# A change to a kernel

A Trainium2 kernel in raw Bass. Each change is traced through the code before it is run; then its result is given, and at the end why.

## The inputs

From the reference program:

~~~python
kernel_name = 'mk_vit_tower_cls_d1_tok_img1024_r4_6b4f64'
~~~

The reference program's inputs, by name, type and shape:

~~~text
x: float32 [16, 3, 96, 96]
cls_tok: float32 [1, 1, 256]
L0_tok_W: float32 [256, 768]
L0_tok_b: float32 [256]
L0_tok_cls_token: float32 [1, 1, 256]
L0_tok_pos_embedding: float32 [1, 37, 256]
L0_attn_wq: float32 [256, 256]
L0_attn_wk: float32 [256, 256]
L0_attn_wv: float32 [256, 256]
L0_attn_wo: float32 [256, 256]
L0_ffn_W1: float32 [1024, 256]
L0_ffn_b1: float32 [1024]
L0_ffn_W2: float32 [256, 1024]
L0_ffn_b2: float32 [256]
L0_ffn_scale: float32 []
~~~

## The kernel

This version passes the check below. Parts that the changes do not touch are left out, as marked.

~~~python
from contextlib import ExitStack
import numpy as np
import concourse.bass as bass
from concourse import mybir
F32 = mybir.dt.float32
F32R = mybir.dt.float32r
ALU = mybir.AluOpType
ACT = mybir.ActivationFunctionType
P = 128
B, CH, IMG, PATCH = 16, 3, 96, 16
NPATCH = (IMG // PATCH) ** 2
S = NPATCH + 2
D = 256
KD = CH * PATCH * PATCH
HID = 1024
EPS = 1e-5
KC, DC, HC = KD // P, D // P, HID // P
HALVES = 2
HB = B // HALVES
HT = HB * S
GROUP_IMAGES = (3, 3, 2)
GH = len(GROUP_IMAGES)
NG = HALVES * GH
GT = max(GROUP_IMAGES) * S
BLOCKS = (P, P, HT - 2 * P)
RANK = 4
PIECES = 3
PK = KC // PIECES
NROWS = 3 + 1 + NPATCH
LO_ROWS = 64
BANK = 512
WARM = 10
OFF_BLOCK = 1e30
C_ID = 0
C_ATT = C_ID + P
C_PM = C_ATT + 3
C_GM = C_PM + HB
C_IM = C_GM + HB
C_SE = C_IM + RANK
C_SP = C_SE + 1
C_IND = C_SP + 1
NCONST = C_IND + GT
# ... lines 43 to 61 left out
def images_of(g):
    return sum(GROUP_IMAGES[:g % GH]), GROUP_IMAGES[g % GH]
def span(g):
    b0, nb = images_of(g)
    return slice(b0 * S, (b0 + nb) * S), nb * S
def build(nc, x_t, w_t, rows, consts, wq, wk, wv_t, wo_t, w1_t, w2_t, b1_t, b2_t, scale, out_t):
    ctx = ExitStack()
    with ctx:
        def sb(name, shape, dt=F32):
            return ctx.enter_context(nc.sbuf_tensor(name, shape, dt))
        def sem(name):
            return ctx.enter_context(nc.semaphore(name))
        scratch = nc.dram_tensor("scratch", [B, D, S], F32, kind="Internal").ap()
# ... lines 75 to 97 left out
        warm = sb("warm", [1, 2])
        warm_in = sb("warm_in", [P, P])
        expo = sb("expo", [GT, 1])
        h = sb("h", [GT, NG, D])
        xn = sb("xn", [GT, NG, D])
# ... lines 103 to 118 left out
        h2 = sb("h2", [GT, NG, D])
        h2T = xT
        x2T = w[:, :, :].rearrange("p k d -> p (k d)")[:, 0:HALVES * DC * HT].rearrange(
            "p (h c t) -> p h c t", h=HALVES, c=DC)
        x2_hi = sb("x2_hi", [P, HALVES, DC, HT], F32R)
        x2_lo = sb("x2_lo", [P, HALVES, DC, HT], F32R)
# ... lines 125 to 127 left out
        ev_raw = sb("ev_raw", [P, D])
        ev_hi = sb("ev_hi", [P, D], F32R)
        ev = sb("ev", [P, HALVES, D], F32R)
        e4 = sb("e4", [P, HALVES, D])
        gm = sb("gm", [P, HALVES, HT])
        even1 = sb("even1", [P, DC, P])
        odd1 = sb("odd1", [P, DC, P])
        even2 = sb("even2", [P, HALVES, DC, P])
        odd2 = sb("odd2", [P, HALVES, DC, RANK * HB])
        outT = tT
        xr_flat = xr[:, :, :, :].rearrange("p h k t -> p (h k t)")
        xh_flat = x_hi[:, :, :, :].rearrange("p h k t -> p (h k t)")
        o2 = [flat[:, HC * HT:HC * HT + len(BLOCKS) * D].rearrange("p (o d) -> p o d", d=D)
# ... lines 141 to 144 left out
        bank = [ctx.enter_context(nc.psum_tensor(f"bank{i}", [P, BANK], F32)) for i in range(8)]
        def tok_bank(g):
            return bank[g % GH]
        def xT_bank(half, c):
            return bank[((3, 4), (1, 2))[half][c]]
        def t_bank(half, c):
            return bank[((5, 6), (3, 4))[half][c]]
        def v_bank(g):
            return bank[(7, 0, 6, 5, 0, 7)[g]]
        def score_bank(g):
            return bank[(3, 4, 5, 1, 2, 6)[g]]
        pT_bank = score_bank
        def oT_bank(g):
            return bank[(7, 0, 6, 5, 3, 4)[g]]
        def o2T_bank(half, c):
            return bank[((3, 4), (2, 6))[half][c]]
        def y_bank(g):
            return bank[(0, 7, 5, 2, 6, 0)[g]]
        def hid_bank(k):
            return bank[(1, 3, 4, 5)[k % 4]]
        def x2T_bank(half, c):
            return bank[((2, 6), (0, 7))[half][c]]
        end_bank = (bank[2], bank[6])
        even_bank, odd_bank = bank[0], bank[7]
# ... lines 169 to 173 left out
        ld_w1, ld_w2, ld_vec = sem("ld_hid_w"), sem("ld_out_w"), sem("ld_vec")
# ... lines 175 to 180 left out
        pe_tok, pe_amat, pe_xT, pe_T, pe_v, pe_s, pe_pT, pe_oT, pe_o2T, pe_y = (
            sem(n) for n in ("pe_tok", "pe_amat", "pe_xT", "pe_T", "pe_v", "pe_s", "pe_pT", "pe_oT", "pe_o2T", "pe_y"))
        pe_x2T, pe_h2T, pe_p, pe_ev, pe_e4, pe_f1, pe_g, pe_out, pe_f2 = (
            sem(n) for n in ("pe_x2T", "pe_h2T", "pe_p", "pe_ev", "pe_e4", "pe_f1", "pe_g", "pe_out", "pe_f2"))
        h_ready, var_ready, rstd_ready, xn_ready, amat_ready, xT_first, xT_second, tT_ready, v_ready = (
            sem(n) for n in ("h_ready", "var_ready", "rstd_ready", "xn_ready", "amat_ready", "xT_first", "xT_second",
                             "tT_ready", "v_ready"))
        sc_ready, exp_ready, pr_ready, pT_ready, oT_ready, o2T_ready, h2_ready = (
            sem(n) for n in ("sc_ready", "exp_ready", "pr_ready", "pT_ready", "oT_ready", "o2T_ready", "h2_ready"))
        x2T_first, x2T_second, x2hi_first, x2hi_second, x2lo_ready, h2T_ready, phi_ready, pm_ready, ev_ready, odd1_ready, even1_ready, even2_ready, odd2_ready, e4_ready, gelu_ready, gs_ready, gm_ready, out_ready = (
            sem(n) for n in ("x2T_first", "x2T_second", "x2hi_first", "x2hi_second", "x2lo_ready", "h2T_ready", "phi_ready", "pm_ready", "ev_ready",
                             "odd1_ready", "even1_ready", "even2_ready", "odd2_ready", "e4_ready",
                             "gelu_ready", "gs_ready", "gm_ready", "out_ready"))
        init_done, dve_chain, warm_ready = sem("init_done"), sem("dve_chain"), sem("warm_ready")
        def factors(half, first, c):
            return x2T[:, half, c, :].rearrange("p (b s) -> p s b", s=S)[:, first:first + 2 * RANK - 1:2, :]
        def inner(t):
            return t.unsqueeze(2).to_broadcast([P, RANK, 4, HB])
        def outer(t):
            return t.unsqueeze(1).to_broadcast([P, RANK, RANK, HB])
        def four(t):
            return t.rearrange("p (i r b) -> p i r b", i=RANK, b=HB)
        block = ctx.enter_context(nc.Block())
        @block.sync
        def _(sync):
# ... lines 206 to 217 left out
            for i in range(PIECES):
                k = slice(PK * i, PK * (i + 1))
                sync.dma_start(xr[:, 1, k, :], x_t[1, :, k, :]).then_inc(ld_x[PIECES + i], 16)
            sync.dma_start(wv_sb[:, :, :], wv_t).then_inc(ld_wv, 16)
            sync.dma_start(w1[:, :, :], w1_t).then_inc(ld_w1, 16)
            sync.dma_start(wo_sb[:, :, :], wo_t).then_inc(ld_wo, 16)
            sync.dma_start(w2[:, :, :], w2_t).then_inc(ld_w2, 16)
            sync.dma_start(b1_sb[:, :], b1_t).then_inc(ld_vec, 16)
            sync.dma_start(b2_sb[:, :], b2_t).then_inc(ld_vec, 16)
            sync.dma_start(scale_sb[:, :], scale.to_broadcast([P, 1])).then_inc(ld_vec, 16)
            for half in range(HALVES):
                for n, (b0, b1) in enumerate(((0, sum(GROUP_IMAGES[:2])), (sum(GROUP_IMAGES[:2]), HB))):
# ... lines 230 to 249 left out
            def powers(n):
                for i in range(GH):
                    t = span(i)[1]
                    pool.wait_ge(var_ready, GH * n + i + 1)
                    nc.gpsimd.tensor_tensor(rstd[0:t, n, i:i + 1], ve[0:t, n, i:i + 1], expo[0:t, 0:1],
                                            ALU.pow).then_inc(rstd_ready, 1)
# ... lines 256 to 269 left out
        def _(act):
            act.wait_ge(init_done, 1)
            nc.scalar.activation(warm[0:1, 0:1], expo[0:1, 0:1], ACT.Exp)
            def x_high(i):
                act.wait_ge(ld_x[i], 16)
                half, k = i // PIECES, slice(PK * (i % PIECES), PK * (i % PIECES + 1))
                nc.scalar.copy(x_hi[:, half, k, :], xr[:, half, k, :]).then_inc(xhi_done, 1)
            def w_high(i):
                for landed in (ld_w0 if i == 0 else ld_w[i:i + 1]):
                    act.wait_ge(landed, 16)
                k = slice(PK * i, PK * (i + 1))
                nc.scalar.copy(w_hi[:, k, :], w[:, k, :]).then_inc(whi_done, 1)
            def h_rows(g):
                n = span(g)[1]
                act.wait_ge(pe_tok, g + 1)
                nc.scalar.copy(h[0:n, g, :], tok_bank(g)[0:n, 0:D]).then_inc(h_ready, 1)
            def move_xT(half):
                act.wait_ge(pe_xT, DC * half + 1)
                nc.scalar.copy(xT[:, half, 0, :], xT_bank(half, 0)[:, 0:HT]).then_inc(xT_first, 1)
            def move_v(g):
                n = span(g)[1]
                act.wait_ge(pe_v, g + 1)
                nc.scalar.copy(v[0:n, g, :], v_bank(g)[0:n, 0:D]).then_inc(v_ready, 1)
            def exps(g):
                n = span(g)[1]
                act.wait_ge(sc_ready, g + 1)
                nc.scalar.activation(pr[0:n, g, 0:n], sc[0:n, g, 0:n], ACT.Exp, bias=negmax[0:n, g:g + 1],
                                     scale=-1.0, accum_out=rsum[0:n, g:g + 1]).then_inc(exp_ready, 1)
            def move_oT(g):
                b0, nb = images_of(g)
                act.wait_ge(pe_oT, g + 1)
                nc.scalar.copy(oT[:, g // GH, b0:b0 + nb, :, :], oT_bank(g)[:, 0:DC * nb * S]
                               .rearrange("p (c b q) -> p b c q", c=DC, b=nb))\
                    .then_inc(oT_ready, 1)
            def move_o2T(half, c):
                act.wait_ge(pe_o2T, DC * half + c + 1)
                nc.scalar.copy(o2T[:, half, c, :], o2T_bank(half, c)[:, 0:HT]).then_inc(o2T_ready, 1)
            def move_x2T(half):
                act.wait_ge(pe_x2T, DC * half + 1)
                nc.scalar.copy(x2_hi[:, half, 0, :], x2T_bank(half, 0)[:, 0:HT]).then_inc(x2hi_first, 1)
                nc.scalar.copy(x2T[:, half, 0, :], x2T_bank(half, 0)[:, 0:HT]).then_inc(x2T_first, 1)
            def first_factors(half):
                act.wait_ge(x2T_first, half + 1)
                act.wait_ge(x2T_second, half + 1)
                if half:
                    act.wait_ge(pe_p, half)
                    act.wait_ge(pe_ev, half)
                for c in range(DC):
                    nc.scalar.copy(four(even1[:, c, :]), inner(factors(half, 1, c))).then_inc(even1_ready, 1)
                for c in range(DC):
                    nc.scalar.copy(four(odd1[:, c, :]), inner(factors(half, 2, c))).then_inc(odd1_ready, 1)
            def move_h2T(half):
                for c in range(DC):
                    act.wait_ge(pe_h2T, DC * half + c + 1)
                    nc.scalar.copy(h2T[:, half, c, :], end_bank[c][:, 0:HT]).then_inc(h2T_ready, 1)
            def p_high(half):
                act.wait_ge(pe_p, half + 1)
                if half:
                    act.wait_ge(pm_ready, half)
                nc.scalar.copy(p_hi[:, :], odd_bank[:, 0:HT]).then_inc(phi_ready, 1)
            def gelus(half, ks):
                for k in ks:
                    act.wait_ge(pe_f1, HC * half + k + 1)
                    if half:
                        act.wait_ge(pe_g, 1)
                    nc.scalar.activation(gr[:, k, :], hid_bank(k)[:, 0:HT], ACT.Gelu,
                                         bias=b1_sb[:, k:k + 1]).then_inc(gelu_ready, 1)
            def w1_high(c):
                act.wait_ge(ld_w1, 16)
                nc.scalar.copy(w1_hi[:, c, :], w1[:, c, :]).then_inc(w1hi_done, 1)
            def w2_high(c):
                act.wait_ge(ld_w2, 16)
                k = slice(4 * c, 4 * c + 4)
                nc.scalar.copy(w2_hi[:, k, :], w2[:, k, :]).then_inc(w2hi_done, 1)
            for i in range(1, PIECES):
                w_high(i)
                x_high(i)
            w_high(0)
            for g in range(GH):
                x_high(PIECES + g)
                h_rows(g)
            act.wait_ge(pe_amat, 1)
            nc.scalar.mul(amat[:, :, :].rearrange("p c d -> p (c d)"), bank[5][:, :], -0.25).then_inc(amat_ready, 1)
            move_xT(0)
            h_rows(3)
            w1_high(0)
            w1_high(1)
            w2_high(0)
            move_v(0)
            for g in range(GH):
                exps(g)
            w2_high(1)
            h_rows(4)
            h_rows(5)
            move_v(1)
            move_oT(0)
            move_v(2)
            move_oT(1)
            move_xT(1)
            move_oT(2)
            move_v(3)
            for g in range(GH, NG):
                exps(g)
            move_v(4)
            move_v(5)
            move_o2T(0, 0)
            nc.scalar.activation(warm[0:1, 1:2], expo[0:1, 0:1], ACT.Gelu)
            for g in range(GH, NG):
                move_oT(g)
            move_x2T(0)
            first_factors(0)
            p_high(0)
            move_o2T(1, 0)
            act.wait_ge(ld_vec, 48)
            gelus(0, range(6))
            move_h2T(0)
            gelus(0, range(6, 7))
            move_h2T(1)
            gelus(0, range(7, HC))
            move_x2T(1)
            first_factors(1)
# ... lines 391 to 393 left out
        def _(dve):
            chained = [0]
            def then(instruction):
                chained[0] += 1
                instruction.then_inc(dve_chain, 1)
                dve.wait_ge(dve_chain, chained[0])
            def w_low(i):
                k = slice(PK * i, PK * (i + 1))
                for landed in (ld_w0 if i == 0 else ld_w[i:i + 1]):
                    dve.wait_ge(landed, 16)
                dve.wait_ge(whi_done, i if i else PIECES)
                nc.vector.tensor_tensor(w_lo[:, k, :], w[:, k, :], w_hi[:, k, :], ALU.subtract).then_inc(wlo_done, 1)
            def x_low(i):
                half, k = i // PIECES, slice(PK * (i % PIECES), PK * (i % PIECES + 1))
                dve.wait_ge(ld_x[i], 16)
                dve.wait_ge(xhi_done, i)
                nc.vector.tensor_tensor(x_lo[:, half, k, :], xr[:, half, k, :], x_hi[:, half, k, :],
                                        ALU.subtract).then_inc(xlo_done, 1)
            def norm_begin(n, rows_, ready, g):
                t, i = span(g)[1], g % GH
                dve.wait_ge(ready, g + 1)
                nc.vector.bn_stats(stats[0:t, n, i, :], rows_[0:t, g, :]).then_inc(dve_chain, 1)
                chained[0] += 1
                return chained[0]
            def norm_end(n, g, stats_written):
                t, i = span(g)[1], g % GH
                dve.wait_ge(dve_chain, stats_written)
                then(nc.vector.bn_aggr(mv[0:t, n, i, :], stats[0:t, n, i, :]))
                nc.vector.tensor_scalar(ve[0:t, n, i:i + 1], mv[0:t, n, i, 1:2], EPS, None, ALU.add)\
                    .then_inc(var_ready, 1)
            def norm_stats(n, rows_, ready, g):
                norm_end(n, g, norm_begin(n, rows_, ready, g))
            def norm_rows(n, rows_, g):
                t, i = span(g)[1], g % GH
                dve.wait_ge(rstd_ready, GH * n + i + 1)
                if n >= HALVES:
                    dve.wait_ge(pe_xT, DC * (n - 1))
                nc.vector.tensor_scalar(xn[0:t, g, :], rows_[0:t, g, :], mv[0:t, n, i, 0:1], rstd[0:t, n, i:i + 1],
                                        ALU.subtract, ALU.mult).then_inc(xn_ready, 1)
            def move_xT(half):
                dve.wait_ge(pe_xT, DC * half + DC)
                nc.vector.tensor_copy(xT[:, half, 1, :], xT_bank(half, 1)[:, 0:HT]).then_inc(xT_second, 1)
            def move_o2T(half, c):
                dve.wait_ge(pe_o2T, DC * half + c + 1)
                nc.vector.tensor_copy(o2T[:, half, c, :], o2T_bank(half, c)[:, 0:HT]).then_inc(o2T_ready, 1)
            def move_T(half):
                for c in range(DC):
                    dve.wait_ge(pe_T, DC * half + c + 1)
                    nc.vector.tensor_copy(tT[:, half, c, :], t_bank(half, c)[:, 0:HT]).then_inc(tT_ready, 1)
            def masked_max(g):
                nb = images_of(g)[1]
                n = nb * S
                dve.wait_ge(pe_s, g + 1)
                nc.vector.tensor_tensor_reduce(
                    out=sc[0:n, g, 0:n].rearrange("p (b k) -> p b k", k=S),
                    in0=score_bank(g)[0:n, 0:n].rearrange("p (b k) -> p b k", k=S),
                    in1=con[0:n, C_ATT:C_ATT + nb].unsqueeze(2).to_broadcast([n, nb, S]),
                    scale=1.0, scalar=3e38, op0=ALU.add, op1=ALU.min,
                    accum_out=negmax[0:n, g:g + 1]).then_inc(sc_ready, 1)
            def softmax_end(g):
                n = span(g)[1]
                dve.wait_ge(exp_ready, g + 1)
                then(nc.vector.reciprocal(rinv[0:n, g:g + 1], rsum[0:n, g:g + 1]))
                nc.vector.tensor_scalar(pr[0:n, g, 0:n], pr[0:n, g, 0:n], rinv[0:n, g:g + 1], None,
                                        ALU.mult).then_inc(pr_ready, 1)
            def move_pT(g):
                n = span(g)[1]
                dve.wait_ge(pe_pT, g + 1)
                nc.vector.tensor_copy(pT[0:n, g, 0:n], pT_bank(g)[0:n, 0:n]).then_inc(pT_ready, 1)
            def residual(g):
                n = span(g)[1]
                dve.wait_ge(pe_y, g + 1)
                nc.vector.tensor_tensor(h2[0:n, g, :], y_bank(g)[0:n, 0:D], h[0:n, g, :], ALU.add)\
                    .then_inc(h2_ready, 1)
            def second_norm(half):
                begun = None
                for g in range(GH * half, GH * (half + 1)):
                    residual(g)
                    if begun is not None:
                        norm_end(2 + half, g - 1, begun)
                    begun = norm_begin(2 + half, h2, h2_ready, g)
                    if g > GH * half:
                        norm_rows(2 + half, h2, g - 1)
                norm_end(2 + half, g, begun)
                norm_rows(2 + half, h2, g)
            def second_T(half):
                dve.wait_ge(pe_x2T, DC * half + DC)
                nc.vector.tensor_copy(x2_hi[:, half, 1, :], x2T_bank(half, 1)[:, 0:HT]).then_inc(x2hi_second, 1)
                nc.vector.tensor_copy(x2T[:, half, 1, :], x2T_bank(half, 1)[:, 0:HT]).then_inc(x2T_second, 1)
            def x2_low(half):
                for c in range(DC):
                    dve.wait_ge((x2T_first, x2T_second)[c], half + 1)
                    nc.vector.tensor_tensor(x2_lo[:, half, c, :], x2T[:, half, c, :], x2_hi[:, half, c, :],
                                            ALU.subtract).then_inc(x2lo_ready, 1)
            def factors_ready(half):
                dve.wait_ge(pe_ev, half + 1)
                then(nc.vector.tensor_scalar(ev_raw[:, :], even_bank[:, 0:D], scale_sb[:, 0:1], None, ALU.mult))
                then(nc.vector.tensor_copy(ev_hi[:, :], ev_raw[:, :]))
                nc.vector.scalar_tensor_tensor(out=ev[:, half, :], in0=ev_raw[:, :],
                                               scalar=con[:, C_SE:C_SE + 1], in1=ev_hi[:, :],
                                               op0=ALU.mult, op1=ALU.subtract).then_inc(ev_ready, 1)
            def second_even(half):
                dve.wait_ge(pe_e4, half + 1)
                for j in range(RANK):
                    rows_ = slice(32 * j, 32 * (j + 1))
                    last = nc.vector.tensor_tensor(
                        e4[rows_, half, :].rearrange("p (i o) -> p i o", i=RANK),
                        even_bank[rows_, j:D:RANK].unsqueeze(1).to_broadcast([32, RANK, D // RANK]),
                        con[rows_, C_IM:C_IM + RANK].unsqueeze(2).to_broadcast([32, RANK, D // RANK]), ALU.mult)
                last.then_inc(e4_ready, 1)
            def projection_parts(half):
                dve.wait_ge(phi_ready, half + 1)
                then(nc.vector.scalar_tensor_tensor(out=p_part[:, :], in0=odd_bank[:, 0:HT],
                                                    scalar=con[:, C_SP:C_SP + 1], in1=p_hi[:, :],
                                                    op0=ALU.mult, op1=ALU.subtract))
                nc.vector.tensor_tensor(
                    pm[:, half, :].rearrange("p (b s) -> p b s", s=S),
                    p_part[:, :].rearrange("p (b s) -> p b s", s=S),
                    con[:, C_PM:C_PM + HB].unsqueeze(2).to_broadcast([P, HB, S]), ALU.mult).then_inc(pm_ready, 1)
            def split_g(half, ks):
                for k in ks:
                    dve.wait_ge(gelu_ready, HC * half + k + 1)
                    if half:
                        dve.wait_ge(pe_out, 1)
                    then(nc.vector.tensor_copy(g_hi[:, k, :], gr[:, k, :]))
                    nc.vector.tensor_tensor(g_lo[:, k, :], gr[:, k, :], g_hi[:, k, :], ALU.subtract)\
                        .then_inc(gs_ready, 1)
# ... lines 521 to 527 left out
            def finish(half):
                for c in range(DC):
                    dve.wait_ge(pe_f2, DC * half + c + 1)
                    dve.wait_ge(h2T_ready, DC * half + c + 1)
                    nc.vector.scalar_tensor_tensor(out=outT[:, half, c, :], in0=end_bank[c][:, 0:HT],
                                                   scalar=b2_sb[:, c:c + 1], in1=h2T[:, half, c, :],
                                                   op0=ALU.add, op1=ALU.add).then_inc(out_ready, 1)
            def w1_low(c):
                dve.wait_ge(w1hi_done, c + 1)
                nc.vector.tensor_tensor(w1_lo[:, c, :], w1[:, c, :], w1_hi[:, c, :], ALU.subtract).then_inc(w1lo_done, 1)
            def w2_low(c):
                k = slice(4 * c, 4 * c + 4)
                dve.wait_ge(w2hi_done, c + 1)
                nc.vector.tensor_tensor(w2_lo[:, k, :], w2[:, k, :], w2_hi[:, k, :], ALU.subtract).then_inc(w2lo_done, 1)
# ... lines 542 to 548 left out
            then(nc.vector.tensor_copy(add_hl[LO_ROWS:LO_ROWS + NROWS, :], add_rows[LO_ROWS:LO_ROWS + NROWS, :]))
            nc.vector.tensor_copy(add_hl[0:NROWS, :], add_rows[0:NROWS, :])
            nc.vector.tensor_tensor(add_hl[LO_ROWS:LO_ROWS + NROWS, :], add_rows[LO_ROWS:LO_ROWS + NROWS, :],
                                    add_hl[LO_ROWS:LO_ROWS + NROWS, :], ALU.subtract).then_inc(rows_done, 1)
            w_low(0)
            x_low(PIECES)
            norm_stats(0, h, h_ready, 0)
            x_low(PIECES + 1)
            norm_stats(0, h, h_ready, 1)
            norm_rows(0, h, 0)
            norm_stats(0, h, h_ready, 2)
            norm_rows(0, h, 1)
            norm_rows(0, h, 2)
            x_low(PIECES + 2)
            move_xT(0)
            norm_stats(1, h, h_ready, 3)
            move_T(0)
            norm_rows(1, h, 3)
            for g in range(GH):
                masked_max(g)
            w1_low(0)
            w1_low(1)
            for g in range(GH):
                softmax_end(g)
            norm_stats(1, h, h_ready, 4)
            norm_rows(1, h, 4)
            for g in range(GH):
                move_pT(g)
            norm_stats(1, h, h_ready, 5)
            norm_rows(1, h, 5)
            w2_low(0)
            move_xT(1)
            move_T(1)
            w2_low(1)
            for g in range(GH, NG):
# ... lines 584 to 591 left out
            x2_low(0)
            dve.wait_ge(ld_vec, 48)
            factors_ready(0)
            projection_parts(0)
            move_o2T(1, 1)
            second_norm(1)
            split_g(0, range(6))
            second_T(1)
            split_g(0, range(6, 7))
            x2_low(1)
            split_g(0, range(7, HC))
            factors_ready(1)
            projection_parts(1)
            second_even(0)
            mask_g(0)
            split_g(1, range(1))
            finish(0)
# ... lines 609 to 613 left out
        def _(pe):
            ident = con[:, C_ID:C_ID + P]
            def three(out, s_hi, s_lo, m_hi, m_lo, start, stop):
                nc.tensor.matmul(out, s_lo, m_hi, start=start, stop=False)
                nc.tensor.matmul(out, s_hi, m_lo, start=False, stop=False)
                return nc.tensor.matmul(out, s_hi, m_hi, start=False, stop=stop)
            def tok_piece(g, i):
                half, (cols, n) = g // GH, span(g)
                for k in range(PK * i, PK * (i + 1)):
                    three(tok_bank(g)[0:n, 0:D], x_hi[:, half, k, cols], x_lo[:, half, k, cols],
                          w_hi[:, k, :], w_lo[:, k, :], k == 0, False)
            def tok_rows(g):
                n = span(g)[1]
                pe.wait_ge(rows_done, 1)
                nc.tensor.matmul(tok_bank(g)[0:n, 0:D], ind[:, 0:n], add_hl[:, :], start=False, stop=True)\
                    .then_inc(pe_tok, 1)
            def tok_group(g, pieces=range(PIECES)):
                pe.wait_ge(h_ready, g - GH + 1)
                pe.wait_ge(wlo_done, PIECES)
                for i in pieces:
                    pe.wait_ge(xlo_done, PIECES + i)
                    tok_piece(g, i)
                if PIECES - 1 in pieces:
                    tok_rows(g)
            def to_T(rows_, half, c, out, done, ready=None, before=0):
                for g in range(half * GH, (half + 1) * GH):
                    cols, n = span(g)
                    if ready is not None:
                        pe.wait_ge(ready, before + g + 1)
                    last = nc.tensor.transpose(out[:, cols], rows_[0:n, g, P * c:P * (c + 1)], ident[0:n, 0:n])
                last.then_inc(done, 1)
            def x_T(half):
                if half:
                    pe.wait_ge(h_ready, NG)
                for c in range(DC):
                    to_T(xn, half, c, xT_bank(half, c), pe_xT, xn_ready)
            def t_T(half):
                pe.wait_ge(amat_ready, 1)
                if half:
                    pe.wait_ge(pT_ready, 2)
                for k in range(DC):
                    pe.wait_ge((xT_first, xT_second)[k], half + 1)
                    for c in range(DC):
                        last = nc.tensor.matmul(t_bank(half, c)[:, 0:HT], amat[:, k, P * c:P * (c + 1)],
                                                xT[:, half, k, :], start=k == 0, stop=k == DC - 1)
                        if k == DC - 1:
                            last.then_inc(pe_T, 1)
            def values(g):
                half, (cols, n) = g // GH, span(g)
                pe.wait_ge(ld_wv, 16)
                if g:
                    pe.wait_ge(*((h_ready, 4), (tT_ready, DC), (pT_ready, GH), (oT_ready, 2), (oT_ready, 1))[g - 1])
                for k in range(DC):
                    last = nc.tensor.matmul(v_bank(g)[0:n, 0:D], xT[:, half, k, cols], wv_sb[:, k, :],
                                            start=k == 0, stop=k == DC - 1)
                last.then_inc(pe_v, 1)
            def scores(g):
                half, (cols, n) = g // GH, span(g)
                pe.wait_ge(tT_ready, DC * (half + 1))
                if half:
                    pe.wait_ge(oT_ready, GH)
                for k in range(DC):
                    last = nc.tensor.matmul(score_bank(g)[0:n, 0:n], tT[:, half, k, cols], xT[:, half, k, cols],
                                            start=k == 0, stop=k == DC - 1)
                last.then_inc(pe_s, 1)
            def attend_T(g):
                n = span(g)[1]
                pe.wait_ge(pr_ready, g + 1)
                nc.tensor.transpose(pT_bank(g)[0:n, 0:n], pr[0:n, g, 0:n], ident[0:n, 0:n]).then_inc(pe_pT, 1)
            def attend(g):
                n = span(g)[1]
                pe.wait_ge(pT_ready, g + 1)
                pe.wait_ge(v_ready, g + 1)
                pe.wait_ge(*((v_ready, 1), (v_ready, 2), (v_ready, 3), (v_ready, 4), (o2T_ready, DC), (o2T_ready, DC))[g])
                for c in range(DC):
                    last = nc.tensor.matmul(oT_bank(g)[:, c * n:(c + 1) * n], v[0:n, g, P * c:P * (c + 1)],
                                            pT[0:n, g, 0:n], start=True, stop=True)
                last.then_inc(pe_oT, 1)
            def o2_T(half):
                pe.wait_ge(*((tT_ready, DC * HALVES), (x2T_first, 1))[half])
                if half:
                    pe.wait_ge(x2T_second, 1)
                pe.wait_ge(ld_o[half], 32)
                for c in range(DC):
                    for i, n in enumerate(BLOCKS):
                        last = nc.tensor.transpose(o2T_bank(half, c)[:, P * i:P * i + n],
                                                   o2[half][0:n, i, P * c:P * (c + 1)], ident[0:n, 0:n])
                    last.then_inc(pe_o2T, 1)
            def project(g):
                half, (cols, n) = g // GH, span(g)
                pe.wait_ge(ld_wo, 16)
                pe.wait_ge(o2T_ready, DC * (half + 1))
                pe.wait_ge(*((v_ready, 5), (v_ready, 6), (oT_ready, 4), (o2T_ready, DC * HALVES),
                             (o2T_ready, DC * HALVES), (ev_ready, 1))[g])
                for k in range(DC):
                    last = nc.tensor.matmul(y_bank(g)[0:n, 0:D], o2T[:, half, k, cols], wo_sb[:, k, :],
                                            start=k == 0, stop=k == DC - 1)
                last.then_inc(pe_y, 1)
            def x2_T(half):
                if half:
                    pe.wait_ge(ev_ready, 1)
                    pe.wait_ge(pm_ready, 1)
                else:
                    pe.wait_ge(pT_ready, NG)
                for c in range(DC):
                    to_T(xn, half, c, x2T_bank(half, c), pe_x2T, xn_ready, NG)
            def h2_T(half):
                if half:
                    pe.wait_ge(h2_ready, NG)
                    pe.wait_ge(h2T_ready, DC)
                else:
                    pe.wait_ge(h2_ready, 5)
                for c in range(DC):
                    to_T(h2, half, c, end_bank[c], pe_h2T)
            def first_even_rows(half):
                pe.wait_ge(even1_ready, DC * (half + 1))
                pe.wait_ge(*((h2_ready, 1), (x2T_first, 2))[half])
                for c in range(DC):
                    last = nc.tensor.transpose(even_bank[:, P * c:P * (c + 1)], even1[:, c, :], ident)
                last.then_inc(pe_ev, 1)
            def projection(half):
                pe.wait_ge(x2T_second, half + 1)
                pe.wait_ge(odd1_ready, DC * (half + 1))
                pe.wait_ge(*((h2_ready, GH), (pm_ready, 1))[half])
                for c in range(DC):
                    last = nc.tensor.matmul(odd_bank[:, 0:HT], odd1[:, c, :], x2T[:, half, c, :],
                                            start=c == 0, stop=c == DC - 1)
                last.then_inc(pe_p, 1)
            def second_even_rows(half):
                pe.wait_ge(even2_ready, DC * (half + 1))
                pe.wait_ge(ev_ready, HALVES)
                for c in range(DC):
                    last = nc.tensor.transpose(even_bank[:, P * c:P * (c + 1)], even2[:, half, c, :], ident)
                last.then_inc(pe_e4, 1)
            def hidden_high(half, k):
                pe.wait_ge(w1lo_done, DC)
                pe.wait_ge(x2hi_first, half + 1)
                if k >= 4:
                    pe.wait_ge(gelu_ready, HC * half + k - 3)
                elif half:
                    pe.wait_ge(gelu_ready, HC - 3 + k)
                else:
                    pe.wait_ge(*((pT_ready, 4), (oT_ready, 5), (oT_ready, NG), (h2_ready, GH))[k])
                cols = slice(P * k, P * (k + 1))
                for c in range(DC):
                    if c:
                        pe.wait_ge(x2hi_second, half + 1)
                    for part in (w1_lo, w1_hi):
                        nc.tensor.matmul(hid_bank(k)[:, 0:HT], part[:, c, cols], x2_hi[:, half, c, :],
                                         start=c == 0 and part is w1_lo, stop=False)
            def hidden_low(half, k):
                for c in range(DC):
                    pe.wait_ge(x2lo_ready, DC * half + c + 1)
                    nc.tensor.matmul(hid_bank(k)[:, 0:HT], w1_hi[:, c, P * k:P * (k + 1)], x2_lo[:, half, c, :],
                                     start=False, stop=False)
            def hidden_low_rank(half, k):
                i, c = k // 2, k % 2
                pe.wait_ge(pm_ready, half + 1)
                pe.wait_ge(ev_ready, half + 1)
                nc.tensor.matmul(hid_bank(k)[:, 0:HT], ev[32 * i:32 * (i + 1), half, P * c:P * (c + 1)],
                                 pm[32 * i:32 * (i + 1), half, :], start=False, stop=True).then_inc(pe_f1, 1)
            def output(half, k, cs):
                pe.wait_ge(*((h2T_ready, DC * HALVES), (out_ready, DC))[half])
                pe.wait_ge(w2lo_done, k // 4 + 1)
                pe.wait_ge(gs_ready, HC * half + k + 1)
                for c in cs:
                    cols = slice(P * c, P * (c + 1))
                    last = three(end_bank[c][:, 0:HT], w2_hi[:, k, cols], w2_lo[:, k, cols], g_hi[:, k, :],
                                 g_lo[:, k, :], k == 0, False)
                return last
            def hidden_on_odd(half):
                pe.wait_ge(gelu_ready, HC * (half + 1))
                pe.wait_ge(odd2_ready, DC * (half + 1))
                pe.wait_ge(pm_ready, HALVES)
                for c in range(DC):
                    for j in range(RANK):
                        last = nc.tensor.matmul(odd_bank[32 * j:32 * (j + 1), 0:HT], odd2[:, half, c, :],
                                                gr[:, DC * j + c, :], start=c == 0, stop=c == DC - 1)
                last.then_inc(pe_g, 1)
            def output_low_rank(half, cs):
                pe.wait_ge(gm_ready, half + 1)
                pe.wait_ge(e4_ready, half + 1)
                for c in cs:
                    nc.tensor.matmul(end_bank[c][:, 0:HT], e4[:, half, P * c:P * (c + 1)], gm[:, half, :],
                                     start=False, stop=True).then_inc(pe_f2, 1)
            def hidden(half, k):
                hidden_high(half, k)
                hidden_low(half, k)
                hidden_low_rank(half, k)
            pe.wait_ge(warm_ready, 1)
            for _ in range(WARM):
                nc.tensor.matmul(bank[7][:, 0:P], warm_in[:, :], warm_in[:, :], start=True, stop=True)
            for k in range(PK):
                pe.wait_ge(ld_w0[k], 16)
                pe.wait_ge(ld_x0[k], 16)
                for g in range(GH):
                    cols, n = span(g)
                    nc.tensor.matmul(tok_bank(g)[0:n, 0:D], xr[:, 0, k, cols], w[:, k, :], start=k == 0, stop=False)
# ... lines 812 to 819 left out
            pe.wait_ge(ld_con, 16)
            for c in range(DC):
                for k in range(DC):
                    last = nc.tensor.matmul(bank[5][:, D * c:D * (c + 1)], wq_sb[:, k, P * c:P * (c + 1)],
                                            wk_sb[:, k, :], start=k == 0, stop=k == DC - 1)
            last.then_inc(pe_amat, 1)
            tok_group(3, range(2))
            x_T(0)
            tok_group(3, range(2, PIECES))
            t_T(0)
            values(0)
            for g in range(GH):
                scores(g)
            tok_group(4)
            tok_group(5, range(2))
            for g in range(GH):
                attend_T(g)
            tok_group(5, range(2, PIECES))
            values(1)
            attend(0)
            values(2)
            attend(1)
            x_T(1)
            attend(2)
            t_T(1)
            values(3)
            for g in range(GH, NG):
                scores(g)
            values(4)
            values(5)
            for g in range(GH, NG):
                attend_T(g)
            o2_T(0)
            attend(3)
            for g in range(GH):
                project(g)
            attend(4)
            attend(5)
            x2_T(0)
            hidden_high(0, 0)
            hidden_high(0, 1)
            first_even_rows(0)
            projection(0)
            hidden_high(0, 2)
            hidden_high(0, 3)
            o2_T(1)
            for k in range(4):
                hidden_low(0, k)
            for k in range(4):
                hidden_low_rank(0, k)
            for g in range(GH, NG):
                project(g)
            hidden(0, 4)
            hidden(0, 5)
            h2_T(0)
            hidden(0, 6)
            h2_T(1)
            hidden(0, 7)
            x2_T(1)
            for k in range(4):
                output(0, k, range(DC))
            first_even_rows(1)
            projection(1)
            for k in range(4, HC):
                last = output(0, k, range(DC))
            last.then_inc(pe_out, 1)
            second_even_rows(0)
            hidden_on_odd(0)
            hidden(1, 0)
            output_low_rank(0, range(DC))
            for k in range(1, HC):
                hidden(1, k)
            for k in range(6):
                output(1, k, range(DC))
            second_even_rows(1)
            hidden_on_odd(1)
            for c in range(DC):
# ... lines 897 to 899 left out
def kernel(x, cls_tok, L0_tok_W, L0_tok_b, L0_tok_cls_token, L0_tok_pos_embedding, L0_attn_wq, L0_attn_wk,
# ... lines 901 to 903 left out
    def chunks(a):
        a = np.asarray(a)
        return np.ascontiguousarray(a.reshape(-1, P, a.shape[1]).transpose(1, 0, 2))
# ... lines 907 to 923 left out
    args = [nc.dram_tensor(k, a.shape, mybir.dt.from_np(a.dtype), kind="ExternalInput").ap() for k, a in arrays.items()]
    out_t = nc.dram_tensor("out_t", (DC, P, B * S), F32, kind="ExternalOutput").ap()
# ... lines 926 to 929 left out
~~~

## The check

Each version is built for the chip and then run in the instruction-level simulator with its race detector on. The run must end, and the outputs must be finite and agree with the reference within bounds. A version can fail by a data race, a semaphore race, a deadlock, NaN or inf, wrong values, a read of memory that it has not written, or a refusal by the build. The simulator fills memory that was never written with NaN and refuses most reads of bytes that still belong to an earlier tile.

## Change 1, to the kernel above

~~~diff
--- before.py
+++ after.py
@@ -30,6 +30,7 @@
 LO_ROWS = 64
 BANK = 512
 WARM = 10
+KEEP = 3
 OFF_BLOCK = 1e30
 C_ID = 0
 C_ATT = C_ID + P
@@ -131,7 +132,8 @@
         e4 = sb("e4", [P, HALVES, D])
         gm = sb("gm", [P, HALVES, HT])
         even1 = sb("even1", [P, DC, P])
-        odd1 = sb("odd1", [P, DC, P])
+        odd1_hi = sb("odd1_hi", [P, DC, P], F32R)
+        odd1_lo = sb("odd1_lo", [P, DC, P], F32R)
         even2 = sb("even2", [P, HALVES, DC, P])
         odd2 = sb("odd2", [P, HALVES, DC, RANK * HB])
         outT = tT
@@ -150,7 +152,7 @@
         def t_bank(half, c):
             return bank[((5, 6), (3, 4))[half][c]]
         def v_bank(g):
-            return bank[(7, 0, 6, 5, 0, 7)[g]]
+            return bank[(7, 0, 6, 5, 0, 1)[g]]
         def score_bank(g):
             return bank[(3, 4, 5, 1, 2, 6)[g]]
         pT_bank = score_bank
@@ -192,8 +194,8 @@
                              "odd1_ready", "even1_ready", "even2_ready", "odd2_ready", "e4_ready",
                              "gelu_ready", "gs_ready", "gm_ready", "out_ready"))
         init_done, dve_chain, warm_ready = sem("init_done"), sem("dve_chain"), sem("warm_ready")
-        def factors(half, first, c):
-            return x2T[:, half, c, :].rearrange("p (b s) -> p s b", s=S)[:, first:first + 2 * RANK - 1:2, :]
+        def factors(half, first, c, part=x2T):
+            return part[:, half, c, :].rearrange("p (b s) -> p s b", s=S)[:, first:first + 2 * RANK - 1:2, :]
         def inner(t):
             return t.unsqueeze(2).to_broadcast([P, RANK, 4, HB])
         def outer(t):
@@ -317,7 +319,10 @@
                 for c in range(DC):
                     nc.scalar.copy(four(even1[:, c, :]), inner(factors(half, 1, c))).then_inc(even1_ready, 1)
                 for c in range(DC):
-                    nc.scalar.copy(four(odd1[:, c, :]), inner(factors(half, 2, c))).then_inc(odd1_ready, 1)
+                    nc.scalar.copy(four(odd1_hi[:, c, :]), inner(factors(half, 2, c, x2_hi))).then_inc(odd1_ready, 1)
+                for c in range(DC):
+                    act.wait_ge(x2lo_ready, DC * half + c + 1)
+                    nc.scalar.copy(four(odd1_lo[:, c, :]), inner(factors(half, 2, c, x2_lo))).then_inc(odd1_ready, 1)
             def move_h2T(half):
                 for c in range(DC):
                     act.wait_ge(pe_h2T, DC * half + c + 1)
@@ -345,23 +350,26 @@
                 w_high(i)
                 x_high(i)
             w_high(0)
-            for g in range(GH):
-                x_high(PIECES + g)
-                h_rows(g)
+            x_high(PIECES)
+            h_rows(0)
+            h_rows(1)
+            x_high(PIECES + 1)
+            h_rows(2)
+            x_high(PIECES + 2)
             act.wait_ge(pe_amat, 1)
             nc.scalar.mul(amat[:, :, :].rearrange("p c d -> p (c d)"), bank[5][:, :], -0.25).then_inc(amat_ready, 1)
             move_xT(0)
             h_rows(3)
             w1_high(0)
-            w1_high(1)
-            w2_high(0)
-            move_v(0)
             for g in range(GH):
                 exps(g)
+            move_v(0)
+            w1_high(1)
+            h_rows(4)
+            move_v(1)
+            w2_high(0)
             w2_high(1)
-            h_rows(4)
             h_rows(5)
-            move_v(1)
             move_oT(0)
             move_v(2)
             move_oT(1)
@@ -371,17 +379,19 @@
             for g in range(GH, NG):
                 exps(g)
             move_v(4)
+            move_o2T(0, 0)
+            move_oT(3)
+            nc.scalar.activation(warm[0:1, 1:2], expo[0:1, 0:1], ACT.Gelu)
             move_v(5)
-            move_o2T(0, 0)
-            nc.scalar.activation(warm[0:1, 1:2], expo[0:1, 0:1], ACT.Gelu)
-            for g in range(GH, NG):
-                move_oT(g)
+            move_oT(4)
             move_x2T(0)
+            move_oT(5)
             first_factors(0)
             p_high(0)
+            act.wait_ge(ld_vec, 48)
+            gelus(0, range(3))
             move_o2T(1, 0)
-            act.wait_ge(ld_vec, 48)
-            gelus(0, range(6))
+            gelus(0, range(3, 6))
             move_h2T(0)
             gelus(0, range(6, 7))
             move_h2T(1)
@@ -472,9 +482,9 @@
                     if begun is not None:
                         norm_end(2 + half, g - 1, begun)
                     begun = norm_begin(2 + half, h2, h2_ready, g)
-                    if g > GH * half:
-                        norm_rows(2 + half, h2, g - 1)
+                norm_rows(2 + half, h2, g - 2)
                 norm_end(2 + half, g, begun)
+                norm_rows(2 + half, h2, g - 1)
                 norm_rows(2 + half, h2, g)
             def second_T(half):
                 dve.wait_ge(pe_x2T, DC * half + DC)
@@ -552,28 +562,28 @@
                                     add_hl[LO_ROWS:LO_ROWS + NROWS, :], ALU.subtract).then_inc(rows_done, 1)
             w_low(0)
             x_low(PIECES)
-            norm_stats(0, h, h_ready, 0)
+            begun = [norm_begin(0, h, h_ready, g) for g in range(2)]
+            norm_end(0, 0, begun[0])
+            norm_end(0, 1, begun[1])
+            norm_stats(0, h, h_ready, 2)
+            for g in range(GH):
+                norm_rows(0, h, g)
+            move_xT(0)
             x_low(PIECES + 1)
-            norm_stats(0, h, h_ready, 1)
-            norm_rows(0, h, 0)
-            norm_stats(0, h, h_ready, 2)
-            norm_rows(0, h, 1)
-            norm_rows(0, h, 2)
             x_low(PIECES + 2)
-            move_xT(0)
+            move_T(0)
             norm_stats(1, h, h_ready, 3)
-            move_T(0)
-            norm_rows(1, h, 3)
             for g in range(GH):
                 masked_max(g)
+            norm_rows(1, h, 3)
             w1_low(0)
-            w1_low(1)
             for g in range(GH):
                 softmax_end(g)
             norm_stats(1, h, h_ready, 4)
-            norm_rows(1, h, 4)
             for g in range(GH):
                 move_pT(g)
+            norm_rows(1, h, 4)
+            w1_low(1)
             norm_stats(1, h, h_ready, 5)
             norm_rows(1, h, 5)
             w2_low(0)
@@ -595,11 +605,10 @@
             projection_parts(0)
             move_o2T(1, 1)
             second_norm(1)
-            split_g(0, range(6))
+            split_g(0, range(2))
             second_T(1)
-            split_g(0, range(6, 7))
+            split_g(0, range(2, HC))
             x2_low(1)
-            split_g(0, range(7, HC))
             factors_ready(1)
             projection_parts(1)
             second_even(0)
@@ -635,18 +644,19 @@
                     tok_piece(g, i)
                 if PIECES - 1 in pieces:
                     tok_rows(g)
-            def to_T(rows_, half, c, out, done, ready=None, before=0):
+            def to_T(rows_, half, out, done, ready=None, before=0):
                 for g in range(half * GH, (half + 1) * GH):
                     cols, n = span(g)
                     if ready is not None:
                         pe.wait_ge(ready, before + g + 1)
-                    last = nc.tensor.transpose(out[:, cols], rows_[0:n, g, P * c:P * (c + 1)], ident[0:n, 0:n])
-                last.then_inc(done, 1)
+                    for c in range(DC):
+                        last = nc.tensor.transpose(out[c][:, cols], rows_[0:n, g, P * c:P * (c + 1)], ident[0:n, 0:n])
+                        if g == (half + 1) * GH - 1:
+                            last.then_inc(done, 1)
             def x_T(half):
                 if half:
                     pe.wait_ge(h_ready, NG)
-                for c in range(DC):
-                    to_T(xn, half, c, xT_bank(half, c), pe_xT, xn_ready)
+                to_T(xn, half, [xT_bank(half, c) for c in range(DC)], pe_xT, xn_ready)
             def t_T(half):
                 pe.wait_ge(amat_ready, 1)
                 if half:
@@ -662,7 +672,7 @@
                 half, (cols, n) = g // GH, span(g)
                 pe.wait_ge(ld_wv, 16)
                 if g:
-                    pe.wait_ge(*((h_ready, 4), (tT_ready, DC), (pT_ready, GH), (oT_ready, 2), (oT_ready, 1))[g - 1])
+                    pe.wait_ge(*((h_ready, 4), (tT_ready, DC), (pT_ready, GH), (oT_ready, 2), (pT_ready, 4))[g - 1])
                 for k in range(DC):
                     last = nc.tensor.matmul(v_bank(g)[0:n, 0:D], xT[:, half, k, cols], wv_sb[:, k, :],
                                             start=k == 0, stop=k == DC - 1)
@@ -703,7 +713,7 @@
                 half, (cols, n) = g // GH, span(g)
                 pe.wait_ge(ld_wo, 16)
                 pe.wait_ge(o2T_ready, DC * (half + 1))
-                pe.wait_ge(*((v_ready, 5), (v_ready, 6), (oT_ready, 4), (o2T_ready, DC * HALVES),
+                pe.wait_ge(*((v_ready, 5), (oT_ready, 1), (oT_ready, 4), (o2T_ready, DC * HALVES),
                              (o2T_ready, DC * HALVES), (ev_ready, 1))[g])
                 for k in range(DC):
                     last = nc.tensor.matmul(y_bank(g)[0:n, 0:D], o2T[:, half, k, cols], wo_sb[:, k, :],
@@ -715,16 +725,14 @@
                     pe.wait_ge(pm_ready, 1)
                 else:
                     pe.wait_ge(pT_ready, NG)
-                for c in range(DC):
-                    to_T(xn, half, c, x2T_bank(half, c), pe_x2T, xn_ready, NG)
+                to_T(xn, half, [x2T_bank(half, c) for c in range(DC)], pe_x2T, xn_ready, NG)
             def h2_T(half):
                 if half:
                     pe.wait_ge(h2_ready, NG)
                     pe.wait_ge(h2T_ready, DC)
                 else:
                     pe.wait_ge(h2_ready, 5)
-                for c in range(DC):
-                    to_T(h2, half, c, end_bank[c], pe_h2T)
+                to_T(h2, half, end_bank, pe_h2T)
             def first_even_rows(half):
                 pe.wait_ge(even1_ready, DC * (half + 1))
                 pe.wait_ge(*((h2_ready, 1), (x2T_first, 2))[half])
@@ -732,12 +740,11 @@
                     last = nc.tensor.transpose(even_bank[:, P * c:P * (c + 1)], even1[:, c, :], ident)
                 last.then_inc(pe_ev, 1)
             def projection(half):
-                pe.wait_ge(x2T_second, half + 1)
-                pe.wait_ge(odd1_ready, DC * (half + 1))
+                pe.wait_ge(odd1_ready, 2 * DC * (half + 1))
                 pe.wait_ge(*((h2_ready, GH), (pm_ready, 1))[half])
                 for c in range(DC):
-                    last = nc.tensor.matmul(odd_bank[:, 0:HT], odd1[:, c, :], x2T[:, half, c, :],
-                                            start=c == 0, stop=c == DC - 1)
+                    last = three(odd_bank[:, 0:HT], odd1_hi[:, c, :], odd1_lo[:, c, :], x2_hi[:, half, c, :],
+                                 x2_lo[:, half, c, :], c == 0, c == DC - 1)
                 last.then_inc(pe_p, 1)
             def second_even_rows(half):
                 pe.wait_ge(even2_ready, DC * (half + 1))
@@ -753,7 +760,7 @@
                 elif half:
                     pe.wait_ge(gelu_ready, HC - 3 + k)
                 else:
-                    pe.wait_ge(*((pT_ready, 4), (oT_ready, 5), (oT_ready, NG), (h2_ready, GH))[k])
+                    pe.wait_ge(*((v_ready, NG), (oT_ready, 5), (oT_ready, NG), (h2_ready, GH))[k])
                 cols = slice(P * k, P * (k + 1))
                 for c in range(DC):
                     if c:
@@ -800,9 +807,11 @@
                 hidden_high(half, k)
                 hidden_low(half, k)
                 hidden_low_rank(half, k)
+            def keep_clock(products):
+                for _ in range(products):
+                    nc.tensor.matmul(bank[4][:, 0:P], warm_in[:, :], warm_in[:, :], start=True, stop=True)
             pe.wait_ge(warm_ready, 1)
-            for _ in range(WARM):
-                nc.tensor.matmul(bank[7][:, 0:P], warm_in[:, :], warm_in[:, :], start=True, stop=True)
+            keep_clock(WARM)
             for k in range(PK):
                 pe.wait_ge(ld_w0[k], 16)
                 pe.wait_ge(ld_x0[k], 16)
@@ -823,19 +832,18 @@
                     last = nc.tensor.matmul(bank[5][:, D * c:D * (c + 1)], wq_sb[:, k, P * c:P * (c + 1)],
                                             wk_sb[:, k, :], start=k == 0, stop=k == DC - 1)
             last.then_inc(pe_amat, 1)
-            tok_group(3, range(2))
+            tok_group(3, range(1))
             x_T(0)
-            tok_group(3, range(2, PIECES))
             t_T(0)
-            values(0)
+            tok_group(3, range(1, PIECES))
             for g in range(GH):
                 scores(g)
+            values(0)
             tok_group(4)
-            tok_group(5, range(2))
+            values(1)
             for g in range(GH):
                 attend_T(g)
-            tok_group(5, range(2, PIECES))
-            values(1)
+            tok_group(5)
             attend(0)
             values(2)
             attend(1)
@@ -846,30 +854,31 @@
             for g in range(GH, NG):
                 scores(g)
             values(4)
-            values(5)
             for g in range(GH, NG):
                 attend_T(g)
             o2_T(0)
             attend(3)
             for g in range(GH):
                 project(g)
+            values(5)
             attend(4)
+            keep_clock(KEEP)
+            x2_T(0)
             attend(5)
-            x2_T(0)
             hidden_high(0, 0)
             hidden_high(0, 1)
             first_even_rows(0)
             projection(0)
             hidden_high(0, 2)
             hidden_high(0, 3)
-            o2_T(1)
             for k in range(4):
                 hidden_low(0, k)
             for k in range(4):
                 hidden_low_rank(0, k)
+            o2_T(1)
+            hidden(0, 4)
             for g in range(GH, NG):
                 project(g)
-            hidden(0, 4)
             hidden(0, 5)
             h2_T(0)
             hidden(0, 6)
@@ -883,11 +892,18 @@
             for k in range(4, HC):
                 last = output(0, k, range(DC))
             last.then_inc(pe_out, 1)
+            for k in range(4):
+                hidden_high(1, k)
+                hidden_low(1, k)
             second_even_rows(0)
             hidden_on_odd(0)
-            hidden(1, 0)
+            hidden_low_rank(1, 0)
+            hidden_low_rank(1, 1)
+            hidden_low_rank(1, 2)
+            hidden_low_rank(1, 3)
+            hidden(1, 4)
             output_low_rank(0, range(DC))
-            for k in range(1, HC):
+            for k in range(5, HC):
                 hidden(1, k)
             for k in range(6):
                 output(1, k, range(DC))
~~~

### Trace

1. Hunks, in the diff's order.
   - `KEEP` is added.
   - `odd1` (F32) becomes `odd1_hi`/`odd1_lo` (F32R).
   - `v_bank(5)` goes from 7 to 1, and `factors` takes `part`.
   - `first_factors` makes four `odd1_ready` increments per half.
   - ACT's order changes (x_high, h_rows, exps, move_v, move_oT, gelus).
   - `second_norm` delays `norm_rows`. DVE's opening, middle and `split_g` orders change.
   - `to_T` puts c innermost.
   - Waits change in `values(5)`, `project(1)`, `projection` and `hidden_high(0,0)`.
   - `keep_clock` uses bank 4.
   - PE's order changes, with `hidden_high`/`hidden_low(1,0..3)` now ahead of `hidden_on_odd(0)`.

2. `odd1_hi`/`odd1_lo`. Each half issues `odd1_ready` for hi c=0,1 and lo c=0,1, so the totals are 4 and 8. `projection` waits for `2 * DC * (half + 1)` = 4, 8, which match. The hi copy reads `x2_hi`. Part c=0 comes from ACT before `x2T_first`, and c=1 from DVE before its `x2T_second` copy. Both semaphores are waited for, and the Trainium skill gives both engines strict FIFO queues. The lo copy waits for `x2lo_ready` 1, 2, then 3, 4. Overwriting in half 1 follows `wait_ge(pe_p, 1)`. `part=x2T` is evaluated after `x2T` is defined.

3. Are the operands legal? All four matmul operands in `three` are F32R tensors written as F32R by ACT or DVE. Each output is [128, 304] fp32, or 1216 bytes of a 2048-byte bank. `start` is on the first product of c=0 only and `stop` on the last of c=1. The term dropped is lo times lo, as in the other `three` products. Growth is 1024 bytes per partition; the total cannot be formed with allocations left out.

4. `projection` dropped `x2T_second`. Does anything still protect bank 7, which is `x2T_bank(1,1)`? `odd1_ready` 8 follows `x2lo_ready` 4, which follows DVE's `x2T` read of bank 7. Both `x2_hi` and `x2_lo` are therefore visible to PE too.

5. Does the lo wait close a cycle? Half 0: `x2_low(0)` precedes `factors_ready(0)` on DVE, so nothing there needs pe_ev. Half 1: DVE runs `split_g(0,0..1)`, `second_T(1)`, `split_g(0,2..7)`, `x2_low(1)`. The last split needs `gelu_ready` 8, and ACT issues `gelus(0,7)` before `move_x2T(1)` and `first_factors(1)`. PE reaches `x2_T(1)` after `hidden(0,7)`, which needs only `gelu_ready` 4 and no `gs_ready`. No cycle.

6. Bank 1 for `values(5)`. Its earlier users are tok 4, xT(1,0) and score/pT 3. `(pT_ready, 4)` covers the pT(3) read, and `scores(3)` had waited for `tT_ready` 4. The next writer, `hidden_high(0,0)`, waits for `v_ready` 6, so `move_v(5)` is done. Bank 7 now has v(0), then oT(0), then y(1), and `(oT_ready, 1)` covers the read. `project(0)` waits for `v_ready` 5 and `project(2)` for `oT_ready` 4. ACT runs `move_v(4)`, `move_o2T(0,0)`, `move_oT(3)` before `move_v(5)`, so PE can reach `values(5)` after `project(2)`. This closes.

7. `keep_clock` in bank 4. At the start nobody has used it. Later its last reader is DVE's `move_o2T(0,1)`, and `project` and `attend(4)` have both waited for `o2T_ready` 2. `attend(5)` then overwrites with `start=True`. `warm_in` is guarded by `warm_ready`.

8. `to_T`. The second bank is now written when the first group is ready. x_T(0): banks 3, 4, unread so far. x_T(1): banks 1, 2 behind `h_ready` 6. x2_T(0): banks 2, 6 behind `pT_ready` 6. h2_T(0): banks 2, 6 behind `h2_ready` 5, covering y(3) and y(4). x2_T(1): banks 0, 7; y(5) in bank 0 is covered by `h2_T(1)` waiting for `h2_ready` 6. Increments 1 and 2 fire on the last group's c=0 and c=1 transposes, in order, so every `DC * half + c + 1` wait still means that bank is complete. These transposes accumulate nothing.

9. Opening. ACT issues x_high 3, h 0, h 1, x_high 4, h 2, x_high 5, giving `xhi_done` 3, 4, 5 for x_low 3, 4, 5. PE's `tok_group(3, range(1))` needs `xlo_done` 3, from `x_low(3)`, which DVE issues before the norms. PE's x_T and t_T precede pieces 1, 2. DVE's `move_xT(0)` precedes x_low 4, 5, and `move_T(0)` follows. No cycle. Two `norm_begin` calls give chain values c+1, c+2; `norm_end` waits for c+1, then its aggregate waits for c+3; the next waits for c+2. All increments are DVE's own and ordered. `var_ready` still counts g = 0, 1, 2.

10. Middle. `norm_stats(1,...,4)` needs `h_rows(4)`, behind exps 0..2, `move_v(0)` and `w1_high(1)`. PE supplies scores, `values(0)` and `tok_group(4)` first. `values(1)` in bank 0 waits for `h_ready` 4, issued earlier. `attend_T` needs `pr_ready` 3, which DVE gives before `norm_stats(4)`. `tok_group(5)` follows, then `h_rows(5)`. `softmax_end` does not need `w1_low(1)`. Closed.

11. `second_norm(1)`: g=3 residual, begin; g=4 residual, end 3, begin 4; g=5 residual, end 4, begin 5; then rows 3, end 5, rows 4, rows 5. Every row set is written once, in `rstd_ready` order. `xn` reuse waits for `pe_xT` 2 or 4.

12. `x2_T(0)` before `attend(5)`: ACT has `move_oT(4)`, `move_x2T(0)`, `move_oT(5)`, the same order. `attend(5)` needs `v_ready` 6, already given. `hidden_high(0,2)` waits for `oT_ready` 6 before writing bank 4.

13. `o2_T(1)` after the low-rank products: those need `pm_ready` 1 and `ev_ready` 1, which DVE gives before `move_o2T(1,1)`. ACT's first three gelus need `pe_f1` 1..3, already issued before `o2_T(1)`. Then `move_o2T(1,0)` lets `project(3)` pass at `o2T_ready` 4. `hidden(0,6)` needs `gelu_ready` 3. `gelus(0,5)` needs `hidden(0,5)`, which precedes `h2_T(0)`. Closed.

14. Second half. `hidden_high(1,k)` waits for `gelu_ready` 5+k for banks 1, 3, 4, 5, whose last gelus are 4..7. `hidden_low` needs `x2lo_ready` 3, 4. `hidden_on_odd(0)` reads `gr` before `gelus(1)`, which waits for `pe_g`. `hidden(1,4)` waits for `gelu_ready` 9; its gelu needs `pe_f1` 9 and `pe_g` 1, both issued by PE before it. The printed DVE order needs `finish(0)` only afterwards. ACT's last lines, `mask_g` and `second_factors` are left out.

15. No fault was found. The riskiest new access is PE overwriting bank 7 and reading `x2_lo` in `projection(1)`, closed by `pe.wait_ge(odd1_ready, 2 * DC * (half + 1))` with ACT's `x2lo_ready` wait behind it. The forecast is a pass; what remains is the unseen lines and the space total.

Verdict before the run: it passes the check (chance of passing: 88 in 100).

### Result

The version passed the check.

## Why change 1 passed

A near version failed with a data race:

~~~text
PsumBankConflict: PSUM bank conflict (core 0): Activation READ(bank1) and the earlier PE WRITE(bank1) both use PSUM bank 1, partitions 0-31, and nothing orders them: the earlier instruction is PE instruction #191 and engine Activation is only synchronized with PE instructions through #186.
Prior Instruction I-948 :  PE Matmult out=[dt.float32@bank1_set:[[512, 128], [1, 128]]] in=[dt.float32@warm_in_set:[[128, 128], [1, 128]], dt.float32@warm_in_set:[[128, 128], [1, 128]]] start_tensor_calc=True stop_tensor_calc=True tile_size=(128, 128) tile_position=(0, 0) 
[cut]
~~~

From that version to this one (the hunks that bear on the fault; 4 others are left out):

~~~diff
--- before.py
+++ after.py
@@ -807,5 +810,5 @@
             def keep_clock(products):
                 for _ in range(products):
-                    nc.tensor.matmul(bank[1][:, 0:P], warm_in[:, :], warm_in[:, :], start=True, stop=True)
+                    nc.tensor.matmul(bank[4][:, 0:P], warm_in[:, :], warm_in[:, :], start=True, stop=True)
             pe.wait_ge(warm_ready, 1)
             keep_clock(WARM)
~~~

The riskiest addition is `keep_clock(KEEP)`: three products whose result nobody uses, issued with no wait of their own right after `values(5)` and `attend(4)`. They are safe only if their PSUM bank holds nothing unread. `nc.tensor.matmul(bank[4][:, 0:P], ...)` picks such a bank. Its previous contents are o2T(0, 1). PE has passed `o2T_ready` 2, in `project(0)` and again in `attend(4)`, so both half-0 moves are complete. The next content, oT(5), is written later by the same engine, and `move_oT(5)` waits for `pe_oT` 6.

The near version wrote `bank[1]`. This change moves v(5) to that bank, and `move_v(5)` waits only for `pe_v` 6. No PE wait for `v_ready` 6 precedes the filler, so the filler can collide with the ACT read or overwrite v(5). The message names a `warm_in` write to bank 1, PE #191, with Activation synchronized only through #186. Two products of `attend(4)` and three fillers after #186 give exactly #191, so the read is likely `move_v(5)`. The message does not name it.

The rule comes from the message and the Trainium skill's PSUM page: two engines' accesses to one bank and quadrant must be ordered. The `odd1_hi`/`odd1_lo` edits play no part in this fault.

On a chip. No chip run of this version is shown, and a pass in the simulator leaves that open.

The trace in hindsight. The forecast was right. Step 7 decided it: bank 4's last reader is covered by `o2T_ready` 2 and `attend(5)` overwrites the filler. It did not contrast this with bank 1, where step 6 had placed v(5).

Step 6, "Its earlier users are tok 4, xT(1,0) and score/pT 3", is incomplete: `tok_bank(1)` is bank 1 too, closed by `tok_group(4)` waiting for `h_ready` 2.

Step 12, "`v_ready` 6, already given", is false: no earlier PE wait asks for 6, and `attend(5)` itself waits. It cannot deadlock, since `move_v(5)` needs only `pe_v` 6 from `values(5)`, and what precedes it on ACT needs no PE work from `attend(5)` or later.

The DVE call of `move_o2T(0, 1)` in step 7 and parts of step 14 rest on left-out lines. The pass settles, for the simulator, the open space total and those hidden lines.

To carry over. When filler matmuls are added to keep the PE clock up, check at each call site that their PSUM bank's last contents have been read behind a wait PE has already passed, and redo this when the same change moves another buffer into that bank.
